# A change to a kernel

A Trainium2 kernel in raw Bass. Each change is traced through the code before it is run; then its result is given, and at the end why.

## The inputs

The reference program's inputs, by name, type and shape:

~~~text
L0_attn_x: float32 [4, 1024, 128]
L0_attn_W1: float32 [128, 256]
L0_attn_b1: float32 [256]
L0_attn_W2: float32 [128, 256]
L0_attn_b2: float32 [256]
L0_attn_conv_w: float32 [256, 4]
L0_attn_conv_b: float32 [256]
L0_attn_A_log: float32 [256, 16]
L0_attn_x_proj_w: float32 [256, 96]
L0_attn_dt_proj_w: float32 [64, 256]
L0_attn_dt_proj_b: float32 [256]
L0_attn_D_skip: float32 [256]
L0_attn_Wo: float32 [256, 128]
L0_attn_bo: float32 [128]
L0_ffn_router_w: float32 [8, 128]
L0_ffn_gate_w: float32 [8, 352, 128]
L0_ffn_up_w: float32 [8, 352, 128]
L0_ffn_down_w: float32 [8, 128, 352]
L0_c: float32 [4, 128]
L0_wmod: float32 [128, 768]
~~~

## The kernel

This version passes the check below. Parts that the changes do not touch are left out, as marked.

~~~python
from contextlib import ExitStack
import concourse.bass as bass
from concourse import mybir
fp32 = mybir.dt.float32
int32 = mybir.dt.int32
ALU = mybir.AluOpType
ACT = mybir.ActivationFunctionType
AX = mybir.AxisListType
ds = bass.ds
P = 128
BATCH, SEQ, HID = 4, 1024, 128
MLP, NSTATE, DTRANK, CONVK = 256, 16, 64, 4
EXPERTS, INTER, TOPK = 8, 352, 2
NTOK = BATCH * SEQ
HALVES = MLP // P
BANK = 512
CH = SEQ // P
SEG = SEQ // BANK
SEGS = NTOK // BANK
CS = BANK // P
STEPS = SEGS * NSTATE
# ... lines 22 to 24 left out
RING, S_SLOTS, DBU_BANKS, DA_SLOTS, C_GROUP, LAG = 6, 3, 3, 6, 4, 3
INNER = [(c * P, min(P, INTER - c * P)) for c in range(-(-INTER // P))]
NIN = len(INNER)
XS_SLOTS = 4
SHARED = BATCH - 1
def tiles_for(rows):
    return rows * TOPK * SEQ // P + EXPERTS - 1
SHARED_TILES, LAST_TILES = -(-tiles_for(SHARED) // XS_SLOTS) * XS_SLOTS, tiles_for(1)
TILES = SHARED_TILES + LAST_TILES
# ... lines 34 to 39 stand in the diff
        eng.wait_ge(signal, count)
def pool_chunks(k):
    s = k // NSTATE
    return 1 + k % 2 if s < 2 else k % 2 if s == SEGS - 1 else 1
def act_scaled(k):
    return sum(CS - pool_chunks(j) for j in range(k + 1))
def pool_scaled(k):
    return sum(pool_chunks(j) > 0 for j in range(k + 1))
# ... lines 48 to 53 stand in the diff
            return ctx.enter_context(nc.sbuf_tensor(name, shape, dt))
        def sem(name):
            return ctx.enter_context(nc.semaphore(name))
        xT = sb("xT", [P, NTOK])
        ident = sb("ident", [P, P])
# ... lines 59 to 65 stand in the diff
        w2 = sb("w2", [P, MLP])
        wo = sb("wo", [P, HALVES, HID])
        xproj = sb("xproj", [P, HALVES, PROJ])
        dtw = sb("dtw", [DTRANK, MLP])
# ... lines 70 to 82 left out
        mod = sb("mod", [P, 6, BATCH])
        modt = sb("modt", [P, 2, BATCH])
        gabo = sb("gabo", [P, BATCH])
        gahalf = sb("gahalf", [P, BATCH])
# ... lines 87 to 97 stand in the diff
        sq = [sb(f"sq{k}", [P, BANK]) for k in range(2)]
        hT = [sb(f"hT{k}", [P, HALO + BANK]) for k in range(2)]
        small = sb("small", [P, 2, 3, CS])
        u = sb("u", [P, 2, HALVES, BANK])
# ... lines 102 to 109 left out
        S = sb("S", [P, S_SLOTS, CS, MLP])
        dA = sb("dA", [P, DA_SLOTS, BANK])
        Cb = sb("Cb", [P, 2, C_GROUP, BANK])
        ring = sb("ring", [P, RING, HALVES, BANK])
# ... lines 114 to 120 stand in the diff
        stat = sb("stat", [P, 3, CS])
        prob = sb("prob", [P, SW])
        ahead = sb("ahead", [P, SW * EXPERTS])
        chosen = sb("chosen", [P, TOPK, RW])
        both = sb("both", [P, RW + RW + EXPERTS])
        ntile = sb("ntile", [P, EXPERTS])
        firsts = sb("firsts", [P, EXPERTS])
        starts = sb("starts", [P, EXPERTS])
        ends = sb("ends", [P, EXPERTS])
# ... lines 130 to 141 stand in the diff
        expert = sb("expert", [P, TILES], int32)
        ring_all = ring[:, :, :, :].rearrange("p r a t -> p (r a t)")
        wmod = ring_all[:, 0:6 * P].rearrange("p (k m) -> p k m", k=6)
        w1 = ring_all[:, 2 * BANK:2 * BANK + MLP]
# ... lines 146 to 148 left out
        GATH_SLOTS = 16
        gath = ring_all[:, 0:GATH_SLOTS * TOPK * HID].rearrange("p (q j h) -> p q j h", j=TOPK, h=HID)
        mix = ring_all[:, GATH_SLOTS * TOPK * HID:GATH_SLOTS * TOPK * HID + CH * HID].rearrange("p (c h) -> p c h", h=HID)
# ... lines 152 to 158 stand in the diff
        both_w = tiles_of(s_all, 4 * NIN * P, 2, INTER + NIN * P)
        psum = ctx.enter_context(nc.psum_tensor("psum", [P, 8 * BANK], fp32))
        def bank(i, n=1):
            return psum[:, i * BANK:(i + n) * BANK]
        PY = bank(0, 2)
        PYc = PY.rearrange("p (c m) -> p c m", c=CS)
        FB, FA, FT = bank(5), bank(6), bank(7)
# ... lines 166 to 168 left out
        PX, PM = bank(6)[:, 0:P], bank(7)
# ... lines 170 to 175 left out
        PIECES = ["fmean", "fvar", "frstd", "u0", "u1", "gate0", "gate1", "uT0", "uT1",
                  "xproj", "bt", "dt0", "dt1", "dT0", "dT1",
                  "yT0", "yT1", "wo", "tmean", "tvar", "trstd", "logit", "rows", "prefix"]
        filled = {n: sem(f"{n}_filled") for n in PIECES}
        read = {n: sem(f"{n}_read") for n in PIECES}
        loaded = {n: sem(f"load_{n}") for n in ("c", "attn", "gateup", "down")}
        loaded_x = [sem(f"loaded_x{b}") for b in range(BATCH)]
        zeroed = sem("zeroed")
        setup = sem("setup")
        siluc_ready, mod_filled, mod_step, a_exp, corr_ready, corr_filled, const_ready = (
            sem(n) for n in ("siluc_ready", "mod_filled", "mod_step", "a_exp", "corr_ready", "corr_filled", "const_ready"))
        sq_ready, lnv_ready, y0_ready, newton, halo_ready, h_ready = (
            [sem(f"{n}{k}") for k in range(2)] for n in ("sq_ready", "lnv_ready", "y0_ready", "newton", "halo_ready", "h_ready"))
        tanh_u, u_ready, gabo_added = sem("tanh_u"), sem("u_ready"), sem("gabo_added")
        av_ready, e_ready, lw_ready, w_ready, softplus_step, delta_ready = (
            sem(n) for n in ("av_ready", "e_ready", "lw_ready", "w_ready", "softplus_step", "delta_ready"))
        c_stored, c_loaded = sem("c_stored"), [sem(f"c_loaded{k}") for k in range(2)]
# ... lines 193 to 218 stand in the diff
        block = ctx.enter_context(nc.Block())
        def cut(f):
            return slice(f * BANK, (f + 1) * BANK)
        def writes(b):
            return 16 * b * TOPK * CS
# ... lines 224 to 228 left out
        SHARED_SEGS = SHARED * SEG
# ... lines 230 to 232 left out
        def tile_schedule(eng, tile, beside, combine):
            for t in range(MIX_STEP + BATCH * CH + 4):
# ... lines 235 to 237 left out
                if t < TILES + 2:
                    rnd = min(t // XS_SLOTS, (TILES - 1) // XS_SLOTS)
# ... lines 240 to 243 left out
        def _(sp):
            sp.dma_start(cT[:, :], cT_d).then_inc(loaded["c"], 16)
            sp.dma_start(wmod, wmod_d.rearrange("h (k m) -> h k m", k=6)).then_inc(loaded["c"], 16)
            sp.dma_start(bo[:, :], bo_d).then_inc(loaded["c"], 16)
            sp.dma_start(xT[:, 0:SEQ], xT_d[:, 0:SEQ]).then_inc(loaded_x[0], 16)
            sp.dma_start(w1, w1_d).then_inc(loaded["attn"], 16)
            sp.dma_start(convb, conv_d.rearrange("d k -> (d k)").partition_broadcast(P)).then_inc(loaded["attn"], 16)
            sp.dma_start(conv[:, :, :], conv_d.rearrange("(a p) m -> p a m", p=P)).then_inc(loaded["attn"], 16)
            sp.dma_start(cols[:, :, :], cols_d.rearrange("p (k a) -> p k a", k=5)).then_inc(loaded["attn"], 16)
            sp.dma_start(A[:, :, :], alog_d.rearrange("(a p) m -> p a m", p=P)).then_inc(loaded["attn"], 16)
            sp.dma_start(w2[:, :], w2_d).then_inc(loaded["attn"], 16)
            sp.dma_start(xproj[:, :, :], xproj_d.rearrange("(a p) m -> p a m", p=P)).then_inc(loaded["attn"], 16)
            sp.dma_start(dtw[:, :], dtw_d).then_inc(loaded["attn"], 16)
            sp.dma_start(wo[:, :, :], wo_d.rearrange("(a p) m -> p a m", p=P)).then_inc(loaded["attn"], 16)
            sp.dma_start(router[:, :], router_d).then_inc(loaded["attn"], 16)
            for b in range(1, BATCH):
                sp.dma_start(xT[:, b * SEQ:(b + 1) * SEQ], xT_d[:, b * SEQ:(b + 1) * SEQ]).then_inc(loaded_x[b], 16)
            def store_rows(f):
                sp.wait_ge(read["xproj"], f + 1)
                sp.dma_start(c_rows[f * NSTATE:(f + 1) * NSTATE, :], xp[DTRANK + NSTATE:PROJ, :]).then_inc(c_stored, 16)
            def load_rows(group_):
                first = group_ * C_GROUP
                sp.wait_ge(c_stored, 16 * (first // NSTATE + 1))
                wait(sp, prod_ready, first - C_GROUP)
                sp.dma_start(Cb[:, group_ % 2, :, :].rearrange("p n t -> p (n t)"),
                             c_rows[first:first + C_GROUP, :].rearrange("n t -> (n t)").partition_broadcast(P)
                             ).then_inc(c_loaded[group_ % 2], 16)
            store_rows(0)
# ... lines 272 to 284 stand in the diff
                clear(i)
            for s in range(SEGS):
                if s + 1 < SEGS:
# ... lines 288 to 295 left out
                if s == SEGS - 1:
                    sp.wait_ge(delta_ready, SEGS * HALVES)
# ... lines 298 to 306 left out
                            clear(early + (group_ - 2) * 3 + i)
            sp.wait_ge(read["dT1"], SEGS)
            sp.wait_ge(table_cleared, 16 * CLEARS)
# ... lines 310 to 351 stand in the diff
            nc.gpsimd.memset(ones[:, :], 1.0).then_inc(setup, 1)
# ... lines 353 to 360 stand in the diff
                                    pattern=[[1, P]], channel_multiplier=-1).then_inc(setup, 1)
            nc.gpsimd.affine_select(out=before[:, :, :], in_=before[:, :, :], compare_op=ALU.is_gt, fill=0.0, base=0,
                                    pattern=[[1, EXPERTS], [-1, EXPERTS]], channel_multiplier=0).then_inc(setup, 1)
            nc.gpsimd.affine_select(out=late[:, :], in_=late[:, :], compare_op=ALU.is_gt, fill=0.0, base=HALO,
# ... lines 365 to 376 stand in the diff
                if front is not None and gap == 17:
                    pool.wait_ge(read["fmean"], front + 1)
                    nc.gpsimd.tensor_scalar(xT[:, cut(front)], xT[:, cut(front)], gabo[:, front // SEG:front // SEG + 1], None,
                                            ALU.add).then_inc(gabo_added, 1)
# ... lines 381 to 386 stand in the diff
                s, n = divmod(k, NSTATE)
                own = pool_chunks(k)
                if own:
                    if n == 0:
                        pool.wait_ge(read["bt"], s + 1)
                        pool.wait_ge(read["dT1"], s + 1)
                    wait(pool, turned_in, HALVES * (k - S_SLOTS + 1))
# ... lines 394 to 396 left out
            pool.wait_ge(mod_step, MOD_STEPS)
# ... lines 398 to 402 left out
            for k in range(STEPS):
# ... lines 404 to 407 left out
                if s % SEG == 0:
                    nc.gpsimd.tensor_copy(state[:, n, :], ring[:, k % RING, :, BANK - 1]).then_inc(kept, 1)
                    pool.wait_ge(kept, s // SEG * NSTATE + n + 1)
                group_, own = divmod(k, C_GROUP)
                pool.wait_ge(c_loaded[group_ % 2], 16 * (group_ // 2 + 1))
                nc.gpsimd.tensor_tensor(ring[:, k % RING], ring[:, k % RING],
                                        Cb[:, group_ % 2, own, :].unsqueeze(1).to_broadcast([P, HALVES, BANK]),
# ... lines 415 to 443 stand in the diff
                return nc.tensor.matmul(out, lhsT, rhs, start=start, stop=stop)
            def turn(out, block_in, start=True):
                return nc.tensor.matmul(out, block_in, ident[0:block_in.shape[0], 0:block_in.shape[0]],
                                        is_transpose=True, start=start, stop=True, skip_group_check=True)
# ... lines 448 to 561 left out
            def prefix(call):
# ... lines 563 to 565 left out
                def work(out):
                    product(out[:, 0:width], below[:, :], both[:, RW:RW + width], True, False)
                    for j in range(1, chunks + 1):
                        at = RW - j * EXPERTS
# ... lines 570 to 572 left out
            def gap_work(gap, window):
                front_, inner_, tail_ = places(gap, window)
                call = routed(window)
# ... lines 576 to 646 left out
            def gate_up(k, par):
# ... lines 648 to 653 left out
                wait(pe, inner_ready, k - 1)
                if k == 1:
                    pe.wait_ge(y_out, SEGS)
# ... lines 657 to 659 left out
            def down(k, par, e):
# ... lines 661 to 663 left out
                wait(pe, o_read, k - 1)
# ... lines 665 to 667 left out
                last.then_inc(o_filled, 1)
            def combine(m):
                h, rest = divmod(m, CH // SEG)
                if rest == 0 and 1 <= h <= BATCH * SEG:
                    h -= 1
                    wait(pe, mt_read, h)
                    pe.wait_ge(mixed, (h + 1) * (CH // SEG * TOPK))
# ... lines 675 to 677 left out
            def tile(k, par, rnd):
                if k == SHARED_TILES:
                    pe.wait_ge(table, 3)
                if k + 1 < TILES:
                    slot = (par + 1) % XS_SLOTS
# ... lines 683 to 695 stand in the diff
            def square(name, f, k):
                act.wait_ge(read[name], f + 1)
                nc.scalar.activation(sq[k][:, :], xc[k][:, :], ACT.Square).then_inc(sq_ready[k], 1)
# ... lines 699 to 704 left out
            def modulate(name, f, k):
                b = f // SEG
                act.wait_ge(read[name], f + 1)
                nc.scalar.activation(hT[k][:, HALO:HALO + BANK], xc[k][:, :], ACT.Identity, scale=mod[:, 3 * k + 1, b:b + 1],
                                     bias=mod[:, 3 * k, b:b + 1]).then_inc(h_ready[k], 1)
            def front(gap, f):
# ... lines 711 to 716 left out
                if gap == 25:
                    wait(act, filled["gate1"], f)
                    old = zeros[:, 0:HALO] if f % SEG == 0 else hT[0][:, BANK:HALO + BANK]
                    nc.scalar.copy(hT[0][:, 0:HALO], old).then_inc(halo_ready[0], 1)
                    act.wait_ge(halo_ready[0], f + 1)
                    modulate("frstd", f, 0)
                if gap in (30, 3):
                    a = int(gap == 3)
                    act.wait_ge(filled[f"u{a}"], f + 1)
                    nc.scalar.activation(u[:, f % 2, a, :], FA, ACT.Tanh, scale=0.5, bias=zhalf[:, a:a + 1]
                                         ).then_inc(read[f"u{a}"], 1)
# ... lines 728 to 737 left out
            def project(gap, f):
# ... lines 739 to 746 left out
                if gap in (13, 15):
                    a = (gap - 13) // 2
                    act.wait_ge(filled[f"dt{a}"], f + 1)
                    wait(act, delta_ready, f * HALVES)
                    nc.scalar.activation(ev[:, a, :], FB, ACT.Abs, bias=cols[:, 3, a:a + 1]).then_inc(av_ready, 1)
                    nc.scalar.activation(rv[:, a, :], FB, ACT.Relu, bias=cols[:, 3, a:a + 1]).then_inc(read[f"dt{a}"], 1)
# ... lines 753 to 759 left out
                if gap in (18, 21):
                    a = (gap - 18) // 3
                    act.wait_ge(read["dt1"], f + 1)
                    wait(act, delta_ready, f * HALVES + a)
                    nc.scalar.activation(FB, ev[:, a, :], ACT.Identity, bias=1.0).then_inc(w_ready, 1)
            def tail(gap, f):
                if gap == 6:
                    act.wait_ge(summed, NSTATE * HALVES * (f + 1))
                    nc.scalar.copy(ysb[:, :, :].rearrange("p c m -> p (c m)"), PY).then_inc(y_out, 1)
# ... lines 769 to 775 left out
            def routing(gap, f):
                if gap == 0:
                    act.wait_ge(route, f * ROUTE_STEPS + 2)
                    nc.scalar.activation(FT[:, 2 * SW:3 * SW], FT[:, SW:2 * SW], ACT.Exp).then_inc(prob_exp, 1)
                if gap == 6:
# ... lines 781 to 787 stand in the diff
                    routing(gap, window - 2)
                if tail_ is not None:
                    tail(gap, tail_)
# ... lines 791 to 794 left out
            def scale_in(k):
                s, n = divmod(k, NSTATE)
                if n == 0:
                    act.wait_ge(read["bt"], s + 1)
                    act.wait_ge(read["dT1"], s + 1)
                wait(act, turned_in, HALVES * (k - S_SLOTS + 1))
# ... lines 801 to 803 left out
            def decay(k, a):
# ... lines 805 to 807 left out
                wait(act, scanned, k * HALVES + a - DA_SLOTS + 1)
                nc.scalar.activation(dA[:, (k * HALVES + a) % DA_SLOTS, :], delta[:, s % 2, a, :], ACT.Exp,
                                     scale=A[:, a, n:n + 1]).then_inc(da_ready, 1)
            act.wait_ge(loaded["c"], 48)
            nc.scalar.activation(siluc[:, :], cT[:, :], ACT.Silu).then_inc(siluc_ready, 1)
            act.wait_ge(loaded["attn"], 16 * ATTN_LOADS)
# ... lines 814 to 820 stand in the diff
            for k in (0, 1):
                scale_in(k)
                for a in range(HALVES):
# ... lines 824 to 837 left out
            act.wait_ge(turned_in, STEPS * HALVES)
            act.wait_ge(loaded["gateup"], 32)
            act.wait_ge(group, GROUP_STEPS)
            def copy_weights(k, par):
                if k == SHARED_TILES:
                    act.wait_ge(table, 3)
                wait(act, u_filled, k - 1)
                e = act.value_load(expert[0:1, ds(k, 1)], min_val=0, max_val=EXPERTS - 1)
                nc.scalar.copy(both_w[:, par % 2, :], gateup_w[:, ds(e * 2 * INTER, INTER + NIN * P)]).then_inc(weights_copied, 1)
# ... lines 847 to 854 left out
            def combine(m):
                h, rest = divmod(m - 3, CH // SEG)
# ... lines 857 to 863 left out
        def _(dve):
# ... lines 865 to 950 left out
            def routing(gap, f):
# ... lines 952 to 973 left out
                if gap == 4:
                    at = g * SW if b == BATCH - 1 else 0
# ... lines 976 to 991 left out
            def tile_places(total, most, then):
                over = past[:, 0:EXPERTS * most].rearrange("p (e k) -> p e k", e=EXPERTS)
                shape = [P, EXPERTS, most]
# ... lines 995 to 1001 left out
            def positions(call):
# ... lines 1003 to 1006 left out
                cut_ = slice(g * CS, g * CS + chunks)
                s = [call * PLACE_STEPS]
                def then(ins):
                    ins.then_inc(place, 1)
                    s[0] = s[0] + 1
                    dve.wait_ge(place, s[0])
                total = FT[:, width:width + EXPERTS]
                slot = FT[:, 2 * RW:2 * RW + width]
                picked = FT[:, 4 * RW:4 * RW + TOPK * width].rearrange("p (j w) -> p j w", j=TOPK)
                found = FT[:, 6 * RW:6 * RW + TOPK * chunks].rearrange("p (j c) -> p j c", j=TOPK)
                dve.wait_ge(filled["prefix"], call + 1)
# ... lines 1018 to 1021 left out
                then(V.tensor_tensor(by_expert(slot), by_expert(FT[:, 0:width]),
                                     starts[:, :].unsqueeze(1).to_broadcast([P, chunks, EXPERTS]), ALU.add))
                if not last:
                    then(V.tensor_tensor(starts[:, :], starts[:, :], total, ALU.add))
                then(V.tensor_tensor(picked, chosen[:, :, 0:width], slot.unsqueeze(1).to_broadcast([P, TOPK, width]), ALU.mult))
# ... lines 1027 to 1038 stand in the diff
                V.tensor_tensor(pt, tile_f[:, 0:n].unsqueeze(2).to_broadcast(shape),
                                ends[:, :].unsqueeze(1).to_broadcast(shape), ALU.is_ge).then_inc(signal, 1)
                dve.wait_ge(signal, count + 1)
                V.reduce_sum(expert_f[:, 0:n], pt, AX.X).then_inc(signal, 1)
                dve.wait_ge(signal, count + 2)
                V.scalar_tensor_tensor(expert[:, first:first + n], expert_f[:, 0:n], float(EXPERTS - 1), zeros[:, 0:n],
# ... lines 1045 to 1051 stand in the diff
                    ins.then_inc(group, 1)
                    s[0] += 1
                    if more:
# ... lines 1055 to 1063 stand in the diff
                if gap == 10:
                    shape = [P, EXPERTS, SHARED * CH]
                    then(V.tensor_tensor(over, free[:, :].unsqueeze(2).to_broadcast(shape),
                                         tile_128[:, 0:SHARED * CH].unsqueeze(1).to_broadcast(shape), ALU.is_gt), True)
# ... lines 1068 to 1076 left out
                if gap == 14:
                    shape = [P, SHARED_TILES, EXPERTS]
# ... lines 1079 to 1082 left out
                if gap == 16:
                    then(V.scalar_tensor_tensor(expert[:, 0:SHARED_TILES], expert_f[:, :], float(EXPERTS - 1),
                                                zeros[:, 0:SHARED_TILES], ALU.min, ALU.add))
                if gap == 17:
                    then(V.tensor_tensor(pt, pt, free[:, :].unsqueeze(1).to_broadcast([P, SHARED_TILES, EXPERTS]), ALU.mult))
                if gap == 18:
# ... lines 1089 to 1103 stand in the diff
                call = routed(window)
                if 0 <= window - 2 < SEGS:
# ... lines 1106 to 1112 stand in the diff
                if inner_ is not None:
                    project(gap, inner_)
                if front_ is not None:
                    front(gap, front_)
            def scan(k, a):
                s, n = divmod(k, NSTATE)
                if a == 0:
                    wait(dve, summed, HALVES * (k - RING + 1))
                    if s % SEG:
                        dve.wait_ge(kept, s // SEG * NSTATE + n + 1)
                dve.wait_ge(turned_in, k * HALVES + a + 1)
                dve.wait_ge(da_ready, k * HALVES + a + 1)
                V.tensor_tensor_scan(ring[:, k % RING, a, :], dA[:, (k * HALVES + a) % DA_SLOTS, :], db(k, a),
                                     state[:, n, a:a + 1] if s % SEG else 0.0, ALU.mult, ALU.add).then_inc(scanned, 1)
            V.memset(mean_w[:, :], 1.0 / HID).then_inc(mod_step, 1)
            V.memset(eps[:, :], LN_EPS).then_inc(mod_step, 1)
            V.memset(half[:, :], 0.5).then_inc(mod_step, 1)
            V.memset(both[:, :], 0.0).then_inc(mod_step, 1)
            V.memset(corr_in[:, :, :], 0.0).then_inc(mod_step, 1)
# ... lines 1132 to 1155 stand in the diff
            for a in range(HALVES):
                V.tensor_scalar(Ddiag[:, a, :], ident[:, :], cols[:, 4, a:a + 1], None, ALU.mult).then_inc(mod_step, 1)
            V.tensor_scalar(b2half[:, :], cols[:, 1, :], 0.5, None, ALU.mult).then_inc(mod_step, 1)
            dve.wait_ge(mod_step, MOD_STEPS)
# ... lines 1160 to 1162 left out
            V.reduce_sum(zhalf[:, :], conv[:, :, :], AX.X).then_inc(const_ready, 1)
# ... lines 1164 to 1168 left out
            V.tensor_tensor(zhalf[:, :], zhalf[:, :], cols[:, 2, :], ALU.add).then_inc(const_ready, 1)
# ... lines 1170 to 1190 left out
            def turned(k, par):
                dve.wait_ge(xt_filled, k + 1)
                wait(dve, u_filled, k - 1)
                V.tensor_copy(xsT[:, par % 2, :], PX).then_inc(xt_read, 1)
            def tile(k, par, rnd):
                if k + 1 < TILES:
                    turned(k + 1, par + 1)
# ... lines 1198 to 1204 stand in the diff
                    dve.wait_ge(u_filled, k + 1)
                    wait(dve, o_filled, k - 1)
                    V.tensor_tensor(innerT[:, par % 2, :], silu[:, par % 2, :], PU(par)[:, 0:NIN * P], ALU.mult
                                    ).then_inc(inner_ready, 1)
            def combine(m):
                b, c = divmod(m, CH)
                if m == 0:
# ... lines 1212 to 1221 stand in the diff
                h, rest = divmod(m - 1, CH // SEG)
                if rest == 0 and 1 <= h <= BATCH * SEG:
                    h -= 1
                    cut = slice(h * BANK, (h + 1) * BANK)
# ... lines 1226 to 1230 left out
def kernel(**inputs):
# ... lines 1232 to 1236 left out
    at, ff = "L0_attn_", "L0_ffn_"
# ... lines 1238 to 1253 left out
    token_tables, result_tables = (
        [nc.dram_tensor(f"{name}{k}", (n, HID), mb.dt.float32, kind="Internal").ap() for k, n in enumerate(sizes)]
# ... lines 1256 to 1260 left out
~~~

## The check

Each version is built for the chip and then run in the instruction-level simulator with its race detector on. The run must end, and the outputs must be finite and agree with the reference within bounds. A version can fail by a data race, a semaphore race, a deadlock, NaN or inf, wrong values, a read of memory that it has not written, or a refusal by the build. The simulator fills memory that was never written with NaN and refuses most reads of bytes that still belong to an earlier tile. The race detector takes semaphore waits and drains, with what follows from them, as order. Queue order serves between TensorE's matmuls and transposes, except in the row-tile case below; on another engine it does not order a compute instruction's write after an earlier compute instruction's read, whatever the distance. It also counts as data races, when nothing orders them, two engines on one PSUM bank and 32-partition quadrant, reads included; two matmuls from different row tiles of one tiling mode into one bank and quadrant; and two Pool instructions in which different Q7 cores both read or both write the same 16 partitions, the cores being counted from each operand's start partition. A wait on an engine's compute instruction covers its earlier compute instructions. Most reads of SBUF or PSUM bytes last written under another tensor's name are refused, padding included.

## Change 1, to the kernel above

~~~diff
--- before.py
+++ after.py
@@ -34,6 +34,7 @@
 REGION = SHARED * SEQ + P
 SPARE_TILES = SHARED_TILES - SHARED * TOPK * SEQ // P
 MIX_STEP = SHARED_TILES + 6
+ROW = HID + 8
 TAIL_GAP, TAIL_TILES = 7, 17
 def wait(eng, signal, count):
     if not (isinstance(count, int) and count <= 0):
@@ -48,6 +49,9 @@
 def adaln_kernel(nc, xT_d, w1_d, w2_d, wo_d, xproj_d, dtw_d, alog_d, conv_d, cols_d, bo_d, router_d,
                  gate_d, up_d, down_d, cT_d, wmod_d, outT_d, xs_d, ys_d):
     c_rows = nc.dram_tensor("c_rows", (SEGS * NSTATE, BANK), fp32, kind="Internal").ap()
+    token_rows = [nc.dram_tensor(f"token_rows{k}", (n, ROW), fp32, kind="Internal").ap()
+                  for k, n in enumerate((EXPERTS * REGION + SPARE_TILES * P, LAST_TILES * P))]
+    results = nc.dram_tensor("results", (TOPK * NTOK + P, HID), fp32, kind="Internal").ap()
     ctx = ExitStack()
     with ctx:
         def sb(name, shape, dt=fp32):
@@ -59,7 +63,7 @@
         mean_w = sb("mean_w", [P, P])
         ones = sb("ones", [P, P])
         below = sb("below", [P, P])
-        zeros = sb("zeros", [P, HID])
+        zeros = sb("zeros", [P, ROW])
         eps = sb("eps", [P, 1])
         half = sb("half", [P, 1])
         w1c = sb("w1c", [P, CONVK, MLP])
@@ -87,11 +91,11 @@
         before = sb("before", [P, EXPERTS, EXPERTS])
         tile_i = sb("tile_i", [P, SHARED_TILES], int32)
         tile_f = sb("tile_f", [P, SHARED_TILES])
+        place_i = sb("place_i", [P, TOPK * CH], int32)
+        place_f = sb("place_f", [P, TOPK, CH])
         lane_i = sb("lane_i", [P, 1], int32)
-        lane_f = sb("lane_f", [P, 1])
         tile_128 = sb("tile_128", [P, SHARED_TILES])
         region_f = sb("region_f", [P, EXPERTS])
-        region_end = sb("region_end", [P, EXPERTS])
         region_1 = sb("region_1", [P, EXPERTS])
         HALO = CONVK - 1
         xc = [sb(f"xc{k}", [P, BANK]) for k in range(2)]
@@ -114,7 +118,7 @@
         state = sb("state", [P, NSTATE, HALVES])
         ysb = sb("ysb", [P, CS, MLP])
         yg = sb("yg", [P, HALVES, BANK])
-        h2r = sb("h2r", [P, CH, HID])
+        h2r = sb("h2r", [P, TOPK, CH, ROW])
         gateup_w = sb("gateup_w", [P, EXPERTS * 2 * INTER + NIN * P - INTER])
         RW = CH * EXPERTS
         SW = CS * EXPERTS
@@ -130,12 +134,9 @@
         totals = sb("totals", [P, EXPERTS])
         pairs8 = sb("pairs8", [P, EXPERTS, EXPERTS])
         pos = sb("pos", [P, TOPK, CH], int32)
-        pos_all = sb("pos_all", [P, SHARED * TOPK, CH])
-        pos_g = sb("pos_g", [P, BATCH * TOPK * CH], int32)
         free = sb("free", [P, EXPERTS])
-        shift = sb("shift", [P, SHARED * TOPK * CH * EXPERTS])
-        moved = sb("moved", [P, SHARED * TOPK * CH])
         tile_row = sb("tile_row", [P, SHARED_TILES], int32)
+        result_at = sb("result_at", [P, 2 * XS_SLOTS], int32)
         wsel = sb("wsel", [P, BATCH, TOPK, CH])
         past = sb("past", [P, SHARED_TILES * EXPERTS])
         expert_f = sb("expert_f", [P, SHARED_TILES])
@@ -152,7 +153,7 @@
         def tiles_of(area, at, count, width=P):
             return area[:, at:at + count * width].rearrange("p (k h) -> p k h", k=count)
         front_all = uT[:, :, :].rearrange("p c m -> p (c m)")
-        xs, xsT = tiles_of(front_all, 0, XS_SLOTS), tiles_of(front_all, XS_SLOTS * P, 2)
+        xs, xsT = tiles_of(front_all, 0, XS_SLOTS, ROW), tiles_of(front_all, (XS_SLOTS + 1) * P, 2)
         ob = tiles_of(xc[0], 0, XS_SLOTS)
         s_all = S[:, :, :, :].rearrange("p r c m -> p (r c m)")
         silu, innerT = (tiles_of(s_all, 2 * k * NIN * P, 2, NIN * P) for k in range(2))
@@ -193,26 +194,27 @@
         scaled_act, scaled_pool, turned_in, da_ready, scanned, kept, prod_ready, summed, y_out, x1_ready = (
             sem(n) for n in ("scaled_act", "scaled_pool", "turned_in", "da_ready", "scanned", "kept", "prod_ready", "summed",
                              "y_out", "x1_ready"))
-        route, prob_exp, chosen_ready, pos_ready, table_cleared, rowstep, place, table, group = (
-            sem(n) for n in ("route", "prob_exp", "chosen_ready", "pos_ready", "table_cleared",
+        route, prob_exp, chosen_ready, places_ready, table_cleared, rowstep, place, table, group = (
+            sem(n) for n in ("route", "prob_exp", "chosen_ready", "places_ready", "table_cleared",
                              "rowstep", "place", "table", "group"))
         written = [sem(f"written{g}") for g in range(SEG)]
         xs_loaded = [sem(f"xs_loaded{k}") for k in range(XS_SLOTS)]
         xt_filled, xt_read, weights_copied, g_filled, u_filled, silu_ready, inner_ready, o_filled, o_read = (
             sem(n) for n in ("xt_filled", "xt_read", "weights_copied", "g_filled", "u_filled", "silu_ready", "inner_ready",
                              "o_filled", "o_read"))
-        ys_stored = [sem(f"ys_stored{k}") for k in range(XS_SLOTS)]
-        gathered = [sem(f"gathered{k}") for k in range(GATH_SLOTS)]
+        given = [sem(f"given{k}") for k in range(XS_SLOTS)]
+        places_read = sem("places_read")
+        results_loaded = [sem(f"results_loaded{k}") for k in range(GATH_SLOTS // CS)]
         mixed, mt_filled, mt_read, stored = (
             sem(n) for n in ("mixed", "mt_filled", "mt_read", "stored"))
         ATTN_LOADS = 10
         FRONT = 13
-        SETUP = 12
-        TABLE_GAP, GROUP_STEPS = 9, 17
+        SETUP = 14
+        TABLE_GAP, GROUP_STEPS = 9, 13
         CLEAR_TILES = 8
         SHARED_CLEARS = -(-(EXPERTS * REGION // P + SPARE_TILES) // CLEAR_TILES)
         CLEARS = SHARED_CLEARS + -(-LAST_TILES // CLEAR_TILES)
-        MOD_STEPS = 23
+        MOD_STEPS = 22
         CONSTS = 7
         PLACE_STEPS = 4
         ROUTE_STEPS = 10
@@ -272,13 +274,13 @@
             load_rows(0)
             load_rows(1)
             def clear(i):
-                table_, piece, tiles = (xs_d[0], i, EXPERTS * REGION // P + SPARE_TILES) if i < SHARED_CLEARS else (
-                    xs_d[1], i - SHARED_CLEARS, LAST_TILES)
+                table_, piece, tiles = (token_rows[0], i, EXPERTS * REGION // P + SPARE_TILES) if i < SHARED_CLEARS else (
+                    token_rows[1], i - SHARED_CLEARS, LAST_TILES)
                 first = piece * CLEAR_TILES
                 n = min(CLEAR_TILES, tiles - first)
                 sp.dma_start(table_[first * P:(first + n) * P, :].rearrange("(k p) h -> p k h", p=P),
-                             zeros[:, :].unsqueeze(1).to_broadcast([P, n, HID])).then_inc(table_cleared, 16)
-            sp.wait_ge(zeroed, 1)
+                             zeros[:, :].unsqueeze(1).to_broadcast([P, n, ROW])).then_inc(table_cleared, 16)
+            sp.wait_ge(zeroed, 2)
             per_seg = NSTATE // C_GROUP
             early = SHARED_CLEARS - 2 * per_seg * 3
             for i in range(early):
@@ -310,42 +312,42 @@
             for g in range(SEG):
                 sp.wait_ge(written[g], writes(SHARED))
             sp.wait_ge(group, GROUP_STEPS)
-            rounds, shared_rounds = -(-TILES // XS_SLOTS), SHARED_TILES // XS_SLOTS
-            def load(i, k, shared):
-                t = i * XS_SLOTS + k
+            def load(t):
+                shared = t < SHARED_TILES
                 row = (sp.value_load(tile_row[0:1, ds(t, 1)], min_val=0, max_val=EXPERTS * REGION + (SPARE_TILES - 1) * P)
                        if shared else (t - SHARED_TILES) * P)
-                if not isinstance(i, int) or i > 0:
-                    sp.wait_ge(xt_filled, t + (1 - XS_SLOTS))
-                sp.dma_start(xs[:, k, :], xs_d[1 - shared][ds(row, P), :]).then_inc(xs_loaded[k], 16)
-            for k in range(XS_SLOTS):
-                load(0, k, True)
-            def store(i, k, shared):
-                t = i * XS_SLOTS + k
-                sp.wait_ge(o_read, t + 1)
-                sp.dma_start(ys_d[1 - shared][ds((t if shared else t - SHARED_TILES) * P, P), :], ob[:, k, :]
-                             ).then_inc(ys_stored[k], 16)
-            for k in range(XS_SLOTS):
-                load(1, k, True)
-            cuts = [0, shared_rounds - 2, shared_rounds, rounds - 3]
-            for first, end in zip(cuts, cuts[1:]):
-                if first == shared_rounds - 2:
+                wait(sp, xt_filled, t - XS_SLOTS + 1)
+                wait(sp, places_read, t - XS_SLOTS + 1)
+                sp.dma_start(xs[:, t % XS_SLOTS, :], token_rows[1 - shared][ds(row, P), :]).then_inc(xs_loaded[t % XS_SLOTS], 16)
+            def load_results(h):
+                at = h % (GATH_SLOTS // CS)
+                wait(sp, mixed, TOPK * CS * (h - GATH_SLOTS // CS + 1))
+                for j in range(TOPK):
+                    first = j * NTOK + h * BANK
+                    sp.dma_start(gath[:, at * CS:(at + 1) * CS, j, :],
+                                 results[first:first + BANK, :].rearrange("(c p) h -> p c h", p=P)).then_inc(results_loaded[at], 16)
+            def results_given(tiles):
+                for k in range(XS_SLOTS):
+                    sp.wait_ge(given[k], 16 * len(range(k, tiles, XS_SLOTS)))
+            for t in range(TILES):
+                if t == SHARED_TILES:
                     for g in range(SEG):
                         sp.wait_ge(written[g], writes(BATCH))
-                for i in range(first, end):
-                    for k in range(XS_SLOTS):
-                        load(i + 2, k, first < shared_rounds - 2)
-                        store(i, k, first < shared_rounds)
-            for t in range((rounds - 3) * XS_SLOTS, TILES):
-                i, k = divmod(t, XS_SLOTS)
-                if t + 2 * XS_SLOTS < TILES:
-                    load(i + 2, k, False)
-                store(i, k, False)
-            for k in range(XS_SLOTS):
-                sp.wait_ge(ys_stored[k], 16 * len(range(k, TILES, XS_SLOTS)))
+                load(t)
+                if t == SHARED_TILES + 8:
+                    results_given(SHARED_TILES)
+                    sp.wait_ge(summed, STEPS * HALVES)
+                    for h in range(GATH_SLOTS // CS):
+                        load_results(h)
+                if t in (SHARED_TILES + 16, SHARED_TILES + 20):
+                    load_results((t - SHARED_TILES) // CS)
+            results_given(TILES)
+            for h in range(SHARED_SEGS, SEGS):
+                load_results(h)
         @block.gpsimd
         def _(pool):
             nc.gpsimd.memset(zeros[:, :], 0.0).then_inc(zeroed, 1)
+            nc.gpsimd.memset(h2r[:, :, :, HID:], 0.0).then_inc(setup, 1)
             nc.gpsimd.memset(ident[:, :], 0.0).then_inc(setup, 1)
             nc.gpsimd.memset(below[:, :], 1.0).then_inc(setup, 1)
             nc.gpsimd.memset(before[:, :, :], 1.0).then_inc(setup, 1)
@@ -353,8 +355,9 @@
             nc.gpsimd.memset(late[:, :], 1.0).then_inc(setup, 1)
             nc.gpsimd.memset(gateup_w[:, EXPERTS * 2 * INTER:], 0.0).then_inc(setup, 1)
             nc.gpsimd.iota(tile_i[:, :], pattern=[[1, SHARED_TILES]], base=0, channel_multiplier=0).then_inc(setup, 1)
+            nc.gpsimd.iota(place_i[:, :], pattern=[[NTOK, TOPK], [P, CH]], base=0, channel_multiplier=1).then_inc(setup, 1)
             nc.gpsimd.iota(lane_i[:, :], pattern=[[1, 1]], base=0, channel_multiplier=1).then_inc(setup, 1)
-            pool.wait_ge(setup, 8)
+            pool.wait_ge(setup, 10)
             nc.gpsimd.affine_select(out=ident[:, :], in_=ident[:, :], compare_op=ALU.not_equal, fill=1.0, base=0,
                                     pattern=[[-1, P]], channel_multiplier=1).then_inc(setup, 1)
             nc.gpsimd.affine_select(out=below[:, :], in_=below[:, :], compare_op=ALU.is_gt, fill=0.0, base=0,
@@ -365,12 +368,20 @@
                                     pattern=[[-1, CONVK]], channel_multiplier=-1).then_inc(setup, 1)
             def scatter(b, c):
                 for j in range(TOPK):
-                    nc.gpsimd.indirect_dma_start(xs_d[int(b == BATCH - 1)],
+                    nc.gpsimd.indirect_dma_start(token_rows[int(b == BATCH - 1)],
                                                  bass.IndirectOffsetOnAxis(ap=pos[:, j, c:c + 1], axis=0),
-                                                 h2r[:, c, :], None).then_inc(written[c // CS], 16)
+                                                 h2r[:, j, c, :], None).then_inc(written[c // CS], 16)
+            def add_places(call, f):
+                b, g = divmod(f, SEG)
+                cut_ = slice(0, CH) if call == SHARED_SEGS else slice(g * CS, (g + 1) * CS)
+                for half_ in range(SEG) if call == SHARED_SEGS else (g,):
+                    wait(pool, written[half_], writes(b))
+                nc.gpsimd.tensor_scalar(h2r[:, :, cut_, HID], place_f[:, :, cut_], float(b * SEQ), None, ALU.add
+                                        ).then_inc(places_ready, 1)
             def scatter_ready(call, f):
                 pool.wait_ge(table_cleared, 16 * CLEARS if call == SHARED_SEGS else 16 * SHARED_CLEARS)
-                pool.wait_ge(pos_ready, call + 1)
+                pool.wait_ge(read["prefix"], call + 1)
+                pool.wait_ge(places_ready, call + 1)
                 pool.wait_ge(read["rows"], f + 1)
             def gap_work(gap, window):
                 front, _, _ = places(gap, window)
@@ -381,6 +392,7 @@
                 f = routed(window)
                 if f is not None and f < SHARED_SEGS and gap in (9, 14, 20, 26):
                     if gap == 9:
+                        add_places(f, f)
                         scatter_ready(f, f)
                     scatter(f // SEG, f % SEG * CS + (9, 14, 20, 26).index(gap))
             def scale_in(k):
@@ -415,29 +427,29 @@
                                         ALU.mult).then_inc(prod_ready, 1)
                 gap_work(2 * n, s)
                 gap_work(2 * n + 1, s)
-            scatter_ready(SHARED_SEGS, SEGS - 1)
-            for c in range(CH):
-                pool.wait_ge(o_filled, TAIL_TILES + 2 * c)
-                scatter(BATCH - 1, c)
-            for g in range(SEG):
-                pool.wait_ge(written[g], writes(BATCH))
-            pool.wait_ge(summed, STEPS * HALVES)
-            for b in range(BATCH):
-                shared = b < SHARED
-                if b in (0, SHARED):
-                    for k in range(XS_SLOTS):
-                        pool.wait_ge(ys_stored[k], 16 * len(range(k, SHARED_TILES if shared else TILES, XS_SLOTS)))
-                    pool.wait_ge(group, GROUP_STEPS)
-                    pool.wait_ge(read["prefix"], SHARED_SEGS + 1)
-                for c in range(CH):
-                    if shared:
-                        pool.wait_ge(o_filled, min(SHARED_TILES + b * CH + c, TILES))
-                    wait(pool, mixed, TOPK * (b * CH + c + 1 - GATH_SLOTS))
-                    for j in range(TOPK):
-                        i = (b * TOPK + j) * CH + c
-                        nc.gpsimd.indirect_dma_start(gath[:, (b * CH + c) % GATH_SLOTS, j, :], None, ys_d[1 - shared],
-                                                     bass.IndirectOffsetOnAxis(ap=pos_g[:, i:i + 1], axis=0)
-                                                     ).then_inc(gathered[(b * CH + c) % GATH_SLOTS], 16)
+            def read_places(t):
+                slot, rnd = t % XS_SLOTS, t // XS_SLOTS
+                pool.wait_ge(xs_loaded[slot], 16 * (rnd + 1))
+                wait(pool, given[slot], 16 * (rnd - 1))
+                nc.gpsimd.tensor_copy(result_at[:, t % (2 * XS_SLOTS):t % (2 * XS_SLOTS) + 1], xs[:, slot, HID:HID + 1]
+                                      ).then_inc(places_read, 1)
+            add_places(SHARED_SEGS, SEGS - 1)
+            for t in range(2):
+                read_places(t)
+            for t in range(TILES):
+                if t + 2 < TILES:
+                    read_places(t + 2)
+                c, rest = divmod(t - TAIL_TILES - 1, 3)
+                if rest == 0 and 0 <= c < CH:
+                    if c == 0:
+                        scatter_ready(SHARED_SEGS, SEGS - 1)
+                    scatter(BATCH - 1, c)
+                pool.wait_ge(places_read, t + 1)
+                pool.wait_ge(o_read, t + 1)
+                nc.gpsimd.indirect_dma_start(results,
+                                             bass.IndirectOffsetOnAxis(ap=result_at[:, t % (2 * XS_SLOTS):t % (2 * XS_SLOTS) + 1],
+                                                                       axis=0),
+                                             ob[:, t % XS_SLOTS, :], None).then_inc(given[t % XS_SLOTS], 16)
         @block.tensor
         def _(pe):
             def product(out, lhsT, rhs, start=True, stop=True):
@@ -683,13 +695,13 @@
                     extra = 1 if par + 1 == XS_SLOTS else 0
                     pe.wait_ge(xs_loaded[slot], 16 * (rnd + extra + 1))
                     wait(pe, xt_read, k + 1)
-                    turn(PX, xs[:, slot, :]).then_inc(xt_filled, 1)
+                    turn(PX, xs[:, slot, 0:HID]).then_inc(xt_filled, 1)
                 if k < TILES:
                     gate_up(k, par)
                 if 0 <= k - 1 < TILES:
                     down(k - 1, par - 1, pe.value_load(expert[0:1, ds(k - 1, 1)], min_val=0, max_val=EXPERTS - 1))
             pe.wait_ge(xs_loaded[0], 16)
-            turn(PX, xs[:, 0, :]).then_inc(xt_filled, 1)
+            turn(PX, xs[:, 0, 0:HID]).then_inc(xt_filled, 1)
             tile_schedule(pe, tile, beside, combine)
         @block.scalar
         def _(act):
@@ -781,7 +793,9 @@
                     b, g = divmod(f, SEG)
                     act.wait_ge(filled["rows"], f + 1)
                     wait(act, written[g], writes(b))
-                    nc.scalar.copy(h2r[:, g * CS:(g + 1) * CS, :].rearrange("p c h -> p (c h)"), FT).then_inc(read["rows"], 1)
+                    nc.scalar.copy(h2r[:, :, g * CS:(g + 1) * CS, 0:HID],
+                                   FT.rearrange("p (c h) -> p c h", c=CS).unsqueeze(1).to_broadcast([P, TOPK, CS, HID])
+                                   ).then_inc(read["rows"], 1)
             def gap_work(gap, window):
                 front_, inner_, tail_ = places(gap, window)
                 if 0 <= window - 2 < SEGS:
@@ -814,7 +828,7 @@
             nc.scalar.activation(A[:, :, :], A[:, :, :], ACT.Exp).then_inc(a_exp, 1)
             act.wait_ge(mod_step, MOD_STEPS)
             act.wait_ge(const_ready, CONSTS)
-            act.wait_ge(zeroed, 1)
+            act.wait_ge(zeroed, 2)
             for window in (-2, -1):
                 for gap in range(GAPS):
                     gap_work(gap, window)
@@ -1027,12 +1041,9 @@
                 then(V.reduce_sum(found, picked.rearrange("p j (c e) -> p j c e", e=EXPERTS), AX.X))
                 for half_ in range(SEG) if last else (g,):
                     wait(dve, written[half_], writes(b))
-                V.tensor_copy(pos[:, :, cut_], found).then_inc(pos_ready, 1)
+                V.tensor_copy(pos[:, :, cut_], found).then_inc(read["prefix"], 1)
                 if last:
-                    V.tensor_copy(pos_g[:, SHARED * TOPK * CH:].rearrange("p (j c) -> p j c", j=TOPK), found).then_inc(read["prefix"], 1)
                     experts_of(SHARED_TILES, LAST_TILES, table, 0)
-                else:
-                    V.tensor_copy(pos_all[:, b * TOPK:(b + 1) * TOPK, cut_], found).then_inc(read["prefix"], 1)
             def experts_of(first, n, signal, count):
                 shape = [P, n, EXPERTS]
                 pt = past[:, 0:n * EXPERTS].rearrange("p (k e) -> p k e", e=EXPERTS)
@@ -1045,7 +1056,7 @@
                                        ALU.min, ALU.add).then_inc(signal, 1)
                 return pt
             def shared_table(gap):
-                s = [{9: 0, 10: 1, 11: 3, 12: 5, 13: 6, 14: 7, 15: 8, 16: 9, 17: 10, 18: 11, 19: 12, 20: 13, 21: 14, 22: 15}[gap]]
+                s = [{9: 0, 10: 1, 11: 3, 12: 5, 13: 6, 14: 7, 15: 8, 16: 9, 17: 10, 18: 11, 19: 12}[gap]]
                 if s[0]:
                     dve.wait_ge(group, s[0])
                 def then(ins, more=False):
@@ -1055,9 +1066,6 @@
                         dve.wait_ge(group, s[0])
                 over = past[:, 0:EXPERTS * SHARED * CH].rearrange("p (e k) -> p e k", e=EXPERTS)
                 pt = past[:, 0:SHARED_TILES * EXPERTS].rearrange("p (k e) -> p k e", e=EXPERTS)
-                n = SHARED * TOPK * CH
-                kept_at = pos_all[:, :, :].rearrange("p j c -> p (j c)")
-                sh = shift[:, :].rearrange("p (k e) -> p k e", e=EXPERTS)
                 if gap == 9:
                     dve.wait_ge(read["prefix"], SHARED_SEGS)
                     then(V.tensor_tensor(free[:, :], starts[:, :], region_f[:, :], ALU.subtract))
@@ -1089,15 +1097,6 @@
                     then(V.reduce_sum(expert_f[:, :], pt, AX.X))
                 if gap == 19:
                     then(V.tensor_tensor(tile_row[:, :], tile_128[:, :], expert_f[:, :], ALU.add))
-                if gap == 20:
-                    shape = [P, n, EXPERTS]
-                    then(V.tensor_tensor(sh, kept_at.unsqueeze(2).to_broadcast(shape),
-                                         region_end[:, :].unsqueeze(1).to_broadcast(shape), ALU.is_ge))
-                if gap == 21:
-                    then(V.tensor_tensor(sh, sh, free[:, :].unsqueeze(1).to_broadcast([P, n, EXPERTS]), ALU.mult))
-                if gap == 22:
-                    then(V.reduce_sum(moved[:, :], sh, AX.X), True)
-                    then(V.tensor_tensor(pos_g[:, 0:n], kept_at, moved[:, :], ALU.subtract))
                     assert s[0] == GROUP_STEPS, s
             def gap_work(gap, window):
                 front_, inner_, tail_ = places(gap, window)
@@ -1106,7 +1105,7 @@
                     routing(gap, window - 2)
                 if call is not None and gap == 7:
                     positions(call)
-                if window == SEGS - 1 and TABLE_GAP <= gap < TABLE_GAP + 14:
+                if window == SEGS - 1 and TABLE_GAP <= gap < TABLE_GAP + 11:
                     shared_table(gap)
                 if tail_ is not None:
                     tail(gap, tail_)
@@ -1132,24 +1131,25 @@
             dve.wait_ge(setup, SETUP)
             V.tensor_copy(tile_f[:, :], tile_i[:, :]).then_inc(mod_step, 1)
             V.tensor_scalar(tile_128[:, :], tile_i[:, :], float(P), None, ALU.mult).then_inc(mod_step, 1)
-            V.tensor_scalar(region_end[:, :], tile_i[:, 1:EXPERTS + 1], float(REGION), None, ALU.mult).then_inc(mod_step, 1)
             V.memset(region_1[:, :], float(REGION)).then_inc(mod_step, 1)
-            V.tensor_copy(lane_f[:, :], lane_i[:, :]).then_inc(mod_step, 1)
+            V.tensor_copy(place_f[:, :, :], place_i[:, :].rearrange("p (j c) -> p j c", j=TOPK)).then_inc(mod_step, 1)
+            dve.wait_ge(zeroed, 1)
+            V.tensor_scalar(zeros[:, HID:HID + 1], lane_i[:, :], float(TOPK * NTOK), None, ALU.add).then_inc(zeroed, 1)
             V.tensor_scalar(region_f[:, :], tile_i[:, 0:EXPERTS], float(REGION), None, ALU.mult).then_inc(mod_step, 1)
             V.tensor_scalar(starts[:, :], tile_i[:, 0:EXPERTS], float(REGION), None, ALU.mult).then_inc(mod_step, 1)
             dve.wait_ge(mod_filled, 1)
             V.tensor_copy(mod[:, :, :], bank(4)[:, 0:6 * BATCH].rearrange("p (k b) -> p k b", k=6)).then_inc(mod_step, 1)
-            dve.wait_ge(mod_step, 13)
+            dve.wait_ge(mod_step, 12)
             gates = mod[:, 2:6:3, :]
             V.tensor_scalar(modt[:, :, :], gates, -1.0, 0.25, ALU.mult, ALU.max).then_inc(mod_step, 1)
-            dve.wait_ge(mod_step, 14)
+            dve.wait_ge(mod_step, 13)
             V.tensor_tensor(modt[:, :, :], modt[:, :, :], gates, ALU.max).then_inc(mod_step, 1)
             V.tensor_scalar(mod[:, 1:5:3, :], mod[:, 1:5:3, :], 1.0, None, ALU.add).then_inc(mod_step, 1)
+            dve.wait_ge(mod_step, 15)
+            V.tensor_scalar(gates, gates, 0.0, 2.0, ALU.is_ge, ALU.mult).then_inc(mod_step, 1)
             dve.wait_ge(mod_step, 16)
-            V.tensor_scalar(gates, gates, 0.0, 2.0, ALU.is_ge, ALU.mult).then_inc(mod_step, 1)
+            V.scalar_tensor_tensor(gates, gates, -1.0, modt[:, :, :], ALU.add, ALU.mult).then_inc(mod_step, 1)
             dve.wait_ge(mod_step, 17)
-            V.scalar_tensor_tensor(gates, gates, -1.0, modt[:, :, :], ALU.add, ALU.mult).then_inc(mod_step, 1)
-            dve.wait_ge(mod_step, 18)
             V.tensor_scalar(gabo[:, :], mod[:, 2, :], bo[:, 0:1], None, ALU.mult).then_inc(mod_step, 1)
             V.tensor_scalar(gahalf[:, :], mod[:, 2, :], 0.5, None, ALU.mult).then_inc(mod_step, 1)
             dve.wait_ge(loaded["attn"], 16 * ATTN_LOADS)
@@ -1198,7 +1198,7 @@
                 if 0 <= k - 2 < TILES:
                     slot = (par - 2) % XS_SLOTS
                     dve.wait_ge(o_filled, k - 1)
-                    wait(dve, ys_stored[slot], 16 * (rnd + (-1 if par < 2 else 0)))
+                    wait(dve, given[slot], 16 * (rnd + (-1 if par < 2 else 0)))
                     V.tensor_copy(ob[:, slot, :], PO(par)).then_inc(o_read, 1)
                 if k < TILES:
                     dve.wait_ge(silu_ready, k + 1)
@@ -1212,10 +1212,11 @@
                     dve.wait_ge(prod_ready, STEPS)
                     dve.wait_ge(summed, STEPS * HALVES)
                 if b < BATCH:
+                    at = m % GATH_SLOTS // CS
                     wait(dve, mt_filled, (m - CH) // (CH // SEG) + 1)
-                    dve.wait_ge(gathered[m % GATH_SLOTS], 16 * TOPK * (m // GATH_SLOTS + 1))
-                    V.tensor_scalar(mix[:, c, :], gath[:, m % GATH_SLOTS, 0, :], wsel[:, b, 0, c:c + 1], None, ALU.mult
-                                    ).then_inc(mixed, 1)
+                    dve.wait_ge(results_loaded[at], 16 * TOPK * (m // GATH_SLOTS + 1))
+                    V.tensor_tensor(mix[:, c, :], gath[:, m % GATH_SLOTS, 0, :], wsel[:, b, 0, c:c + 1].to_broadcast([P, HID]),
+                                    ALU.mult).then_inc(mixed, 1)
                     dve.wait_ge(mixed, 2 * m + 1)
                     V.scalar_tensor_tensor(mix[:, c, :], gath[:, m % GATH_SLOTS, 1, :], wsel[:, b, 1, c:c + 1],
                                            mix[:, c, :], ALU.mult, ALU.add).then_inc(mixed, 1)
~~~

### Trace

1. Hunks in order.
- Constants: `ROW` = 136.
- DRAM: `token_rows` (rows of 136) and `results` (8320 x 128) replace the uses of `xs_d` and `ys_d`.
- SBUF: `zeros` and `h2r` widen, `place_i`, `place_f` and `result_at` appear, and `lane_f`, `region_end`, `pos_all`, `pos_g`, `shift` and `moved` go.
- Views: `xs` becomes 136 wide and `xsT` starts at 640.
- Semaphores: `places_ready`, `given`, `places_read` and `results_loaded` come in. `pos_ready`, `ys_stored` and `gathered` go out.
- Counts: SETUP 14, GROUP_STEPS 13, MOD_STEPS 22.
- SP: clears, loads and result loads.
- Pool: memset, iota, `add_places`, and scatters of results through `result_at`.
- PE: `turn` takes `0:HID`.
- ACT: the row copy is broadcast over j.
- DVE: `positions`, `shared_table`, setup steps, `given`, and a mix made with `tensor_tensor`.

2. Setup counts. Before the Pool wait stand ones, ident, below, before, late and gateup_w (six memsets), tile_i and lane_i: eight. The h2r memset and the place_i iota make ten, and four `affine_select` make 14. Both constants agree. On DVE, mod_step gets five memsets, tile_f, tile_128, region_1, place_f, region_f and starts: 11. The mod copy makes 12. Then come modt 13, max 14, scale 15, is_ge 16, stt 17, gabo 18, gahalf 19, Ddiag 21 and b2half 22. Each printed wait fits; any literal mod_step wait in left-out lines is unseen.

3. `zeroed`. Pool increments first; DVE executes `dve.wait_ge(zeroed, 1)` and adds the second. SP and ACT wait for 2. The two increments are ordered, so no wait can be met by a different pair. Column 128 then holds lane + 8192. DVE's other printed uses of `zeros` stay in columns 0 to 55.

4. Space. h2r grows from 4096 to 8704 B. `zeros`, `place_i`, `place_f` and `result_at` add 192 B. Removed: 32 + 4 + 192 + 256 + 1536 + 192 = 2212 B. Net growth is about 2.6 KB per partition; the total cannot be formed from the printed lines. In uT, `xs` takes 4 * 136 = 544 floats and `xsT` 640 to 896; they do not overlap, and this fits if uT is CS x MLP = 1024 floats, whose declaration is left out.

5. Row tags. `place_i` is j * 4096 + c * 128 + p, and `add_places` adds b * 1024, giving j * NTOK + token. It is exact in fp32. Is the tag overwritten while an earlier scatter reads it? `wait(pool, written[half_], writes(b))` closes this: at b = 1 the count is 128, exactly the 4 * 2 * 16 of batch 0's half. Columns 129 to 135 are written by the memset, so no unwritten bytes travel. `scatter_ready` waits for `places_ready`, `read["prefix"]` and `read["rows"]`, so tag, index and data have all landed. ACT's copy has four dimensions on each side, all in free steps after partition, and reads one bank.

6. `read["prefix"]` now rises on the `pos` copy, once per call as before, and that copy is the last printed read of `found`. `shared_table` runs gaps 9 to 19, and gap 19 starts at 12 and ends at 13, so the assert holds. The gap bound of 11 covers them.

7. Tiles: 56 shared, 23 last, 79 total. SP's `load(4)` waits for xt_filled 1 and places_read 1, so both readers of slot 0 have finished. `read_places(8)`: slot 0, rnd 2, waits for given[0] >= 16, which is tile 0, the previous user of `result_at` column 0. DVE at k = 6 (par 2, rnd 1) waits for 16 on slot 0, again tile 0, before tile 4 overwrites `ob`. At k = 80, rnd is clamped to 19; if par then counts on to 4, the wait is 16 * 19 for tile 78, the rounds before its own. The lines defining par are left out.

8. Deadlock in the tail? Pool at t = 18 waits for `read["prefix"]` 7 and `read["rows"]` 8. Tiles 0 to 17 have been given by then, so DVE may run to k = 23 before `given` stops it. TAIL_TILES is 17, though the schedule of `beside` is left out. Batch 3's scatters fall at t = 18, 21, ..., 39. SP needs them at t = 56, and Pool at t = 39 needs only tile 41 loaded. No cycle.

9. Result loads. At t = 64 SP waits for tiles 0 to 55 given, which needs nothing loaded after 64. `given[k]` >= 224 cannot be filled early, because a slot's next DMA follows the previous completion through DVE's wait. `summed` frees the ring before `gath` is written. `load_results(4)` at t = 72 needs mixed 8, or m = 0 to 3. With m starting at step 62, as MIX_STEP suggests, those fall at steps 62 to 65, before SP's `load(72)` can be held. `load_results(6)` needs mixed 24 and all tiles given; m = 24 would come at step 86, after the last o_read at step 80. At m = 16 DVE waits for results_loaded[0] >= 64, two rounds of two DMAs, and the second round is issued only after mixed 8.

10. Do two result scatters write the same row? Real pairs have unique rows. Padding rows carry 8192 + lane, unique within one tile since tile starts are multiples of 128. Yet spare tiles carry the same 128 rows: at most 55 of the 56 shared tiles hold tokens, and several padded tiles can stand next to each other. The order for tile t is only against tile t - 4, through `given`. The Trainium skill (DMA: Bandwidth & Descriptors) states that DMAs sharing an engine or queue are not ordered in their writes. So rows 8192 to 8319 can be written by two scatters in flight.

11. Does that harm values? `load_results` ends at row j * 4096 + 4096, at most 8192, so the spare rows are never read. The data there is finite: cleared tokens give zero outputs. What remains is whether the detector follows an indirect destination to its rows and counts this pair. Neither the printed lines nor the Trainium skill settles that. The old `scatter` also kept several DMAs in flight into one table, but to distinct rows, so it decides nothing about overlap.

12. Operands. Pool's new compute instructions touch only SBUF and start at partition 0, so their cores match. `tensor_copy` from fp32 to int32 holds integers below 2^24. The mix `tensor_tensor` has both inputs in SBUF from partition 0. Its following read of `mix` has `wait_ge(mixed, 2 * m + 1)`.

13. Weighing. All counts and buffer reuses traced close. The riskiest access is the scatter into `results` through `result_at`. Its live rows are closed by `results_given`, and its index columns by the `given` wait in `read_places`. The unordered spare-row writes are the one open place, possible as a reported data race but harmless to the outputs. The forecast is a pass, with a data race as the main alternative.

Verdict before the run: it passes the check (chance of passing: 64 in 100).

### Result

The version failed with a data race.

~~~text
RaceCondition: Single-core race (core 0)
WRITE(results) without proper synchronization with prior op WRITE(results) that updates given0 to 224, but this WRITE only waited on given0 >= 208. Both are SDMA packets (numbered per (queue, engine) ring, over the whole run, in the order their producers registered them): prior is packet #116 on SWDGE queue 0 (qPoolDynamic) engine 11; current is packet #117 on SWDGE queue 0 (qPoolDynamic) engine 11: same ring (engine 11), but no packet from #116 up to (not including) #117 carries DMB or WB, and a bit on the later packet itself orders nothing before it. Remedy: DMB or WB on the earlier packet ( [cut]
Prior Instruction I-2662 :  PL DMACopy out=[dt.float32@results_set:[[128, 8320], [1, 128]]] in=[dt.float32@xc0_set:[[512, 128], [1, 128]], dt.int32@result_at_set+4:[[8, 128], [1, 1]], R[Pool_last_index_2660]] queue=qPoolDynamic mode=Copy oob_is_err=True cce_op=AluOpType.bypass single_packet=False ant_dge_precooked=False  update:S[given0]+=16
Current Instruction I-2670 :  PL DMACopy out=[dt.float32@results_set:[[128, 8320], [1, 128]]] in=[dt.float32@xc0_set+128:[[512, 128], [1, 128]], dt.int32@result_at_set+5:[[8, 128], [1, 1]], R[Pool_last_index_2668]] queue=qPoolDynamic mode=Copy oob_is_err=True cce_op=AluOpType.bypass single_packet=False ant_dge_precooked=False  update:S[given1]+=16
~~~

## Trying a fix

Step 10 found it. `given0` reaching 224 is tile 52's scatter (`I-2662`) and `I-2670` is tile 53's, on `given1`; both write spare rows of `results`. Pool's 208 covers only tile 48. Each scatter must wait for its predecessor's full `given` count. The remedy text is cut.

~~~diff
--- before.py
+++ after.py
@@ -447,4 +447,5 @@
                 pool.wait_ge(places_read, t + 1)
                 pool.wait_ge(o_read, t + 1)
+                wait(pool, given[(t - 1) % XS_SLOTS], 16 * ((t - 1) // XS_SLOTS + 1))
                 nc.gpsimd.indirect_dma_start(results,
                                              bass.IndirectOffsetOnAxis(ap=result_at[:, t % (2 * XS_SLOTS):t % (2 * XS_SLOTS) + 1],
~~~

Tile 53 now waits for `given[0]` >= 224, and by the same formula each scatter waits for its predecessor; at tile 0 the count is 0 and `wait` emits nothing. The awaited DMA is already issued and needs nothing later from Pool, so no cycle arises. No space or total changes. The main risk is a hidden second fault, perhaps in result loads or the unseen mixing lines. Chance of passing: 80 in 100.

The patched version passed the check.

The run confirms that chaining each result scatter behind its predecessor clears the check; the patched version was not run on a chip. It adds more order than needed, since scatters whose rows differ lose their overlap too. "Pool's 208 covers only tile 48" is loosely put: Pool inherits 208 through `o_read` from DVE's wait on `given[slot]`, and it covers slot 0's 13 scatters, tiles 0, 4 and so on to 48. No other printed place needs the wait.

## Why change 1 failed

The deciding rule is the check's: a data race fails, and only semaphore waits and drains, with what follows from them, would order two writes of `results`. The Trainium skill's page "DMA: Bandwidth & Descriptors" agrees that sharing an engine or queue does not order writes.

On a chip the race is harmless to the outputs: `load_results` stops at row 8192, so neither write is read.

In the earlier kernel each tile stored to its own rows, `ys_d[1 - shared][ds((t if shared else t - SHARED_TILES) * P, P), :]`.

The trace in hindsight. Step 10 found the fault: "rows 8192 to 8319 can be written by two scatters in flight." Step 11 then let it go, saying that "Neither the printed lines nor the Trainium skill settles" whether the detector counts it. The check's text gives the rule, and it states no exemption for DRAM or for data that nothing reads.

Only the detector's resolution of indirect rows was unstated. Step 11 set the old `scatter` aside, yet its several unordered DMAs into one table passed, which rules out a detector that takes the whole table as written. What remained was one that follows rows, which must report this pair, or one that ignores indirect writes, for which nothing printed spoke.

Step 13 ranked the pair as merely possible. With up to eight spare tiles (`SPARE_TILES`) and at most 55 of 56 tiles holding tokens, overlap was close to sure. The other counts recheck: SETUP 14, MOD_STEPS 22, the 8 and 24 of `mixed`. The patched version does not have this fault: its scatters still share the spare rows, but one at a time.

To carry over. When padding entries are sent to a shared dump row by indirect DMA, check that two scatters in flight cannot name the same row. This check reports unordered writes to it as a race even where nothing reads the row.
